# Routing one-hot lanes: work for some token tiles divided between VectorE and ScalarE, with new negated operands and semaphore counts

A Trainium2 kernel in raw Bass, reviewed for correctness before it was run.

## The reference

~~~python
import numpy as np
import jax
import jax.numpy as jnp
def _softmax(x, axis=-1):
    return jax.nn.softmax(x, axis=axis)
def _gelu(x):
    return jax.nn.gelu(x, approximate=True)
def _silu(x):
    return jax.nn.silu(x)
def _sigmoid(x):
    return jax.nn.sigmoid(x)
def _layernorm(x, axis=-1, eps=1e-05):
    m = jnp.mean(x, axis=axis, keepdims=True)
    v = jnp.var(x, axis=axis, keepdims=True)
    return (x - m) / jnp.sqrt(v + eps)
def _scatter_add(tgt, idx, src, axis=0):
    return tgt.at[idx].add(src)
def _segment_sum(src, seg, n):
    return jax.ops.segment_sum(src, seg, n)
kernel_name = 'mk_prb_d1_jaxref_r4_9857e3'
def setup_inputs(seed: int=0):
    np.random.seed(seed)
    _w = jnp.asarray
    def _L0_attn_setup():
        import jax, jax.numpy as jnp
        import numpy as np
        import math
        DIM, NHEAD, WINDOW = (256, 16, 128)
        DK = DIM // NHEAD
        key = jax.random.key(seed)
        k1, k2, k3 = jax.random.split(key, 3)
        x = jax.random.normal(k1, (4, 512, DIM), dtype=jnp.float32)
        w_qkv = jax.random.normal(k2, (3 * DIM, DIM), dtype=jnp.float32) * (1.0 / math.sqrt(DIM))
        w_proj = jax.random.normal(k3, (DIM, DIM), dtype=jnp.float32) * (1.0 / math.sqrt(DIM))
        return {'x': x, 'w_qkv': w_qkv, 'w_proj': w_proj}
    _L0_attn_in = _L0_attn_setup()
    def _L0_ffn_setup():
        import jax, jax.numpy as jnp
        import numpy as np
        B, S, H, I, E, K = (2, 128, 256, 128, 64, 8)
        key = jax.random.key(seed)
        ks = jax.random.split(key, 8)
        return {'hidden_states': jax.random.normal(ks[0], (B, S, H), dtype=jnp.float32), 'router_w': jax.random.normal(ks[1], (H, E), dtype=jnp.float32) * 0.02, 'shared_gate_w': jax.random.normal(ks[2], (H, I), dtype=jnp.float32) * 0.02, 'shared_up_w': jax.random.normal(ks[3], (H, I), dtype=jnp.float32) * 0.02, 'shared_down_w': jax.random.normal(ks[4], (I, H), dtype=jnp.float32) * 0.02, 'expert_gate_k': jax.random.normal(ks[5], (E, H, I), dtype=jnp.float32) * 0.02, 'expert_up_k': jax.random.normal(ks[6], (E, H, I), dtype=jnp.float32) * 0.02, 'expert_down_k': jax.random.normal(ks[7], (E, I, H), dtype=jnp.float32) * 0.02}
    _L0_ffn_in = _L0_ffn_setup()
    _d = {'L0_attn_x': _L0_attn_in['x'], 'L0_attn_w_qkv': _L0_attn_in['w_qkv'], 'L0_attn_w_proj': _L0_attn_in['w_proj'], 'L0_ffn_router_w': _L0_ffn_in['router_w'], 'L0_ffn_shared_gate_w': _L0_ffn_in['shared_gate_w'], 'L0_ffn_shared_up_w': _L0_ffn_in['shared_up_w'], 'L0_ffn_shared_down_w': _L0_ffn_in['shared_down_w'], 'L0_ffn_expert_gate_k': _L0_ffn_in['expert_gate_k'], 'L0_ffn_expert_up_k': _L0_ffn_in['expert_up_k'], 'L0_ffn_expert_down_k': _L0_ffn_in['expert_down_k']}
    _x0 = _d['L0_attn_x']
    _d['L0_attn_x'] = jax.random.normal(jax.random.fold_in(jax.random.key(seed), 1), (4, 1024, 256), dtype=_x0.dtype)
    del _x0
    return _d
def reference(L0_attn_x, L0_attn_w_qkv, L0_attn_w_proj, L0_ffn_router_w, L0_ffn_shared_gate_w, L0_ffn_shared_up_w, L0_ffn_shared_down_w, L0_ffn_expert_gate_k, L0_ffn_expert_up_k, L0_ffn_expert_down_k):
    def _L0_attn_ref(x, w_qkv, w_proj):
        import jax, jax.numpy as jnp
        import numpy as np
        import math
        DIM, NHEAD, WINDOW = (256, 16, 128)
        DK = DIM // NHEAD
        B, T, C = x.shape
        qkv = jnp.einsum('btc,oc->bto', x, w_qkv)
        q, k, v = jnp.split(qkv, 3, axis=-1)
        def heads(t):
            return t.reshape(B, T, NHEAD, DK).transpose(0, 2, 1, 3)
        q, k, v = (heads(q), heads(k), heads(v))
        attn = jnp.einsum('bhqd,bhkd->bhqk', q, k) / math.sqrt(DK)
        idx = jnp.arange(T)
        mask = jnp.abs(idx[None, :] - idx[:, None]) > WINDOW
        attn = jnp.where(mask[None, None], -1000000000.0, attn)
        p = jax.nn.softmax(attn, axis=-1)
        out = jnp.einsum('bhqk,bhkd->bhqd', p, v)
        out = out.transpose(0, 2, 1, 3).reshape(B, T, C)
        return jnp.einsum('btc,oc->bto', out, w_proj)
    def _L0_ffn_ref(hidden_states, router_w, shared_gate_w, shared_up_w, shared_down_w, expert_gate_k, expert_up_k, expert_down_k):
        import jax, jax.numpy as jnp
        import numpy as np
        B, S, H, I, E, K = (2, 128, 256, 128, 64, 8)
        logits = jnp.einsum('bsh,he->bse', hidden_states.astype(jnp.float32), router_w)
        affinity = jax.nn.sigmoid(logits)
        top_scores, top_idx = jax.lax.top_k(affinity, K)
        top_w = top_scores / (jnp.sum(top_scores, axis=-1, keepdims=True) + 1e-09)
        one_hot = jax.nn.one_hot(top_idx, E, dtype=top_w.dtype)
        router_mask = jnp.einsum('bske,bsk->bse', one_hot, top_w).astype(hidden_states.dtype)
        shared = jnp.einsum('bsi,ih->bsh', jax.nn.silu(hidden_states @ shared_gate_w) * (hidden_states @ shared_up_w), shared_down_w)
        gate_out = jnp.einsum('bsh,ehi->bsei', hidden_states, expert_gate_k)
        up_out = jnp.einsum('bsh,ehi->bsei', hidden_states, expert_up_k)
        expert_act = jax.nn.silu(gate_out) * up_out
        routed = jnp.einsum('bsei,eih->bsh', expert_act * router_mask[..., None], expert_down_k)
        return shared + routed
    x = L0_attn_x
    xn = _layernorm(x, axis=-1)
    x = x + _L0_attn_ref(xn, L0_attn_w_qkv, L0_attn_w_proj) + _L0_ffn_ref(xn, L0_ffn_router_w, L0_ffn_shared_gate_w, L0_ffn_shared_up_w, L0_ffn_shared_down_w, L0_ffn_expert_gate_k, L0_ffn_expert_up_k, L0_ffn_expert_down_k)
    return x
_drawn_inputs = setup_inputs
def setup_inputs(seed=0):
    import zlib
    import numpy as np
    out = dict(_drawn_inputs(seed))
    spreads = {}
    factors = {'L0_ffn_router_w': 8.0,
     'L0_ffn_shared_gate_w': 4.846,
     'L0_ffn_shared_up_w': 4.784,
     'L0_ffn_shared_down_w': 4.809,
     'L0_ffn_expert_gate_k': 8.0,
     'L0_ffn_expert_up_k': 8.0,
     'L0_ffn_expert_down_k': 8.0}
    for name, (base, spread) in spreads.items():
        noise = np.random.default_rng([zlib.crc32(name.encode()), seed]).standard_normal(out[name].shape)
        drawn = base * np.exp(spread * noise) if base else spread * noise
        out[name] = jnp.asarray(drawn.astype(out[name].dtype))
    for name, factor in factors.items():
        out[name] = (out[name] * factor).astype(out[name].dtype)
    return out
~~~

## The kernel before

This version passed the check below.

Parts that the change does not touch are left out, as marked.

~~~python
from contextlib import ExitStack
from itertools import count
import numpy as np
import concourse.bass as bass
from concourse import mybir
F32 = mybir.dt.float32
BF16 = mybir.dt.bfloat16
F16 = mybir.dt.float16
I32 = mybir.dt.int32
ALU = mybir.AluOpType
ACT = mybir.ActivationFunctionType
AX = mybir.AxisListType
P = 128
B, T, D = 4, 1024, 256
NTOK = B * T
NTILE = NTOK // P
NH, DK = 16, 16
TT = T // P
NE, K, I = 64, 8, 128
EPS = 1e-5
MAGIC = float(0x5F3759DF)
NEG = -1.0e30
CH = 512
NCH = NTOK // CH
TPC = CH // P
NSPLIT = 3
NQK, NROWS = 3, 3
Q_RUNS, K_RUNS = ((0, 3, 0), (3, 2, 1), (5, 1, 2)), ((0, 3, 0), (3, 2, 0), (5, 1, 0))
KS = 6 * DK
KM = KS + 2
NU = B * NH
HG = 4
NG = NU // HG
NQ = 2
GPB = NG // B
NB_ROUTED = (NTOK * K) // P + NE
W_COL = D
ROW = D + NE
WCOLS = 2 * 2 * I + D
XR = 16
WR = 16
WARM = 8
YR = 4
MB = 3
HIGH = NTOK // 2 - 1
MINE = float(1 << 20)
IOTA = 6 * P + 2 * MB
VALUE = IOTA + NB_ROUTED
NCONST = VALUE + NTILE
LAG = 2
CUT = TT // 2 + 1
PARTS = (0, CUT), (CUT, TT)
PACK, PACK_BITS = 4, 6
WORD = (1 << (PACK * PACK_BITS)) - 1
NUMBER = count()
# ... lines 56 to 63 left out
def project(nc, ctx, x, w_qk, w_vr, w_exp, c_f32, keep):
    q_d, k_d, rows_d = keep["q_d"], keep["k_d"], keep["rows_d"]
    ident, cb, v_sb, banks, res = keep["ident"], keep["cb"], keep["v_sb"], keep["banks"], keep["res"]
    consts, chosen, base, slot, iota, xT_all = keep["routing"]
    before, ones_b = cb[:, P:2 * P], cb[:, 2 * P:3 * P]
    def sb(name, shape, dt=F32):
        return ctx.enter_context(nc.sbuf_tensor(name, shape, dt))
    def sem(name):
        return ctx.enter_context(nc.semaphore(name))
# ... lines 73 to 85 left out
    XT, QK, VR, CNT = 0, 2, 5, 7
    EACH = 3
    NITEM = 4 * NCH
    BETWEEN = EACH * NCH + 1
# ... lines 90 to 104 left out
    weights_ready, rows_ready = sem("weights_ready"), sem("rows_ready")
    def reach(engine, semaphore, value):
        if value > 0:
            engine.wait_ge(semaphore, value)
    HALF = TPC // 2
    def load_half(queue, half, semaphore):
# ... lines 111 to 143 left out
    def scalar(act):
# ... lines 145 to 147 left out
        def take_vr(c, t):
# ... lines 149 to 151 left out
            if t == 0:
                reach(act, aff_ready, c - 1)
            nc.scalar.activation(ex[:, c % 2, t, :], banks[VR + t % 2][:, D:D + NE], ACT.Exp, scale=-1.0
                                 ).then_inc(vr_free, 1)
        def add_one(c):
            act.wait_ge(vr_free, (c + 1) * TPC)
            nc.scalar.activation(ex[:, c % 2, :, :], ex[:, c % 2, :, :], ACT.Copy, bias=1.0).then_inc(ex_ready, 1)
        def take_hi(n):
# ... lines 160 to 163 left out
            nc.scalar.activation(parts[:, c % 2, o, 0, :], banks[QK + n % NQK][:, :], ACT.Copy,
                                 scale=0.25 if o < 2 else 1.0).then_inc(hi_ready, 1)
        def take_mid(n):
            c, o = divmod(n, 4)
# ... lines 168 to 200 left out
    def gpsimd(pool):
# ... lines 202 to 206 left out
        for c in range(NCH):
# ... lines 208 to 212 left out
            nc.gpsimd.tensor_tensor(weights[:, :, :], aff[:, c % 2, :, :],
                                    chosen[:, (c + 1) * TPC:(c + 2) * TPC, :], ALU.mult
                                    ).then_inc(weights_ready, 1)
            pool.wait_ge(weights_ready, c + 1)
            nc.gpsimd.tensor_tensor(rows[:, c % NROWS, :, W_COL:W_COL + NE], weights[:, :, :],
                                    rsum[:, c % 2, 1, :].unsqueeze(2).to_broadcast([P, TPC, NE]),
                                    ALU.mult).then_inc(rows_ready, 1)
            low(items(c)[EACH - 1])
        for n in range(EACH * NCH, NITEM):
            low(n)
    def vector(dve):
# ... lines 224 to 239 left out
        def means(c):
            _, w = columns(c)
            var.wait()
            var.done(nc.vector.tensor_scalar(small[:, 5, w], small[:, 0, w], 0.5, None, ALU.mult))
            var.done(nc.vector.tensor_tensor(small[:, 1, w], small[:, 1, w], small[:, 1, w], ALU.mult))
            var.done(nc.vector.tensor_scalar(small[:, 2, w], small[:, 2, w], 1.0 / D, EPS, ALU.mult, ALU.add))
        def variance(c):
            _, w = columns(c)
            var.wait()
            var.done(nc.vector.scalar_tensor_tensor(small[:, 3, w], small[:, 1, w], 0.25, small[:, 2, w],
                                                    ALU.mult, ALU.add))
        def halve(c):
            _, w = columns(c)
            var.wait()
            var.done(nc.vector.tensor_scalar(small[:, 7, w].bitcast(I32), small[:, 3, w].bitcast(I32), 1, None,
                                             ALU.logical_shift_right))
        def guess(c):
            _, w = columns(c)
            var.wait()
            var.done(nc.vector.tensor_scalar(small[:, 6, w].bitcast(I32), small[:, 7, w].bitcast(I32), -1.0, MAGIC,
                                             ALU.mult, ALU.add))
        ROOT = 6, 4, 6, 9
        def square(c, n):
            _, w = columns(c)
            var.wait()
            var.done(nc.vector.tensor_tensor(small[:, 7, w], small[:, ROOT[n], w], small[:, ROOT[n], w], ALU.mult))
        def error(c):
            _, w = columns(c)
            var.wait()
            var.done(nc.vector.scalar_tensor_tensor(small[:, 8, w], small[:, 7, w], -0.5, small[:, 3, w],
                                                    ALU.mult, ALU.mult))
        def better(c, n):
            _, w = columns(c)
            var.wait()
            var.done(nc.vector.scalar_tensor_tensor(small[:, ROOT[n + 1], w], small[:, 8, w], 1.5,
                                                    small[:, ROOT[n], w], ALU.add, ALU.mult))
        def roots(c):
            sums(c)
# ... lines 278 to 285 left out
        def normalise(c):
# ... lines 287 to 291 left out
            for t in range(TPC):
                at = columns(c)[0] + t
                done = nc.vector.tensor_scalar(rows[:, c % NROWS, t, 0:D], res[:, c * TPC + t, :],
                                               small[:, 5, at:at + 1], small[:, 9, at:at + 1],
                                               ALU.subtract, ALU.mult)
                if c == 0:
                    done.then_inc(tile_normal, 1)
            if c > 0:
                done.then_inc(xn_ready, 1)
        def leave(n):
# ... lines 302 to 304 left out
            nc.vector.scalar_tensor_tensor(rest[:, n % NQK, :], banks[QK + n % NQK][:, :], 0.25 if o < 2 else 1.0,
                                           parts[:, c % 2, o, 0, :], ALU.mult, ALU.subtract
                                           ).then_inc(rest_ready, 1)
        left["leave"] = leave
# ... lines 309 to 322 left out
        def choose(c):
            cho.wait()
            nc.vector.tensor_scalar(chosen[:, (c + 1) * TPC:(c + 2) * TPC, :], marked[:, :, :], 0.0, None,
                                    ALU.is_lt).then_inc(chosen_ready, 1)
            cho.done(nc.vector.tensor_scalar(rsum[:, c % 2, 0, :], rsum[:, c % 2, 0, :], 1e-9, None, ALU.add))
        def share(c):
            cho.wait()
# ... lines 330 to 342 left out
        dve.wait_ge(consts_in, 16)
        nc.vector.tensor_copy(iota[:, :], consts[:, IOTA:IOTA + NB_ROUTED])
        nc.vector.memset(base[:, 1, :], 0.0).then_inc(dve_c, 1)
        moments(1)
# ... lines 347 to 474 left out
            "vr_free": vr_free, "count_read": count_read, "lo_ready": lo_ready, "rows_ready": rows_ready,
            "counted": dve_c, "late_items": range(BETWEEN, NITEM)}
    return (sync, scalar, gpsimd, vector, tensor), left
def load_weights(sp, keep, w_exp, e):
    place = e % WR
    sp.dma_start(keep["wb"][:, place * WCOLS:(place + 1) * WCOLS], w_exp[e, :, :]).then_inc(keep["w_in"][place], 16)
def fields(engine, table, n, at, most):
    regs = [engine.alloc_register(f"entry_{next(NUMBER)}") for k in range(n)]
    engine.load(regs, table[0:1, bass.ds(at, n)])
    return [bass.RuntimeValue.of_register_unchecked(reg, min_val=0, max_val=most) for reg in regs]
def unpack(words, k, most):
    word = words[k // PACK]
    return ((word >> (PACK_BITS * (k % PACK))) & ((1 << PACK_BITS) - 1)).with_bounds(min_val=0, max_val=most)
def expert_of(words, k):
    return unpack(words, k, NE - 1)
def place_of(words, k):
    word = words[k // PACK]
    return ((word >> (PACK_BITS * (k % PACK))) & (WR - 1)).with_bounds(min_val=0, max_val=WR - 1)
def route(nc, ctx, keep, w_exp, left):
    meta_d = keep["meta_d"]
    consts, chosen, base, slot, iota, xT_all = keep["routing"]
    meta, packed, idx8, slot_ids, banks = (keep[name] for name in ("meta", "packed", "idx8", "slot_ids", "banks"))
    ident, res, w_sh, ends_row = keep["ident"], keep["res"], keep["w_sh"], keep["ends_row"]
    def sb(name, shape, dt=F32):
        return ctx.enter_context(nc.sbuf_tensor(name, shape, dt))
    def sem(name):
        return ctx.enter_context(nc.semaphore(name))
    HB = 3
    hot_b = left["rows"].rearrange("p n t c -> p (n t c)").bitcast(F16).rearrange("p (n k b) -> p n k b", n=HB, k=K)
    hot_l = sb("hot_lanes", [P, HB, K, P], F16)
    hot_v = [tile.bitcast(F16).rearrange("p (k l) -> p k l", k=K) for tile in
             (consts[:, 0:K * P // 2], *(chosen.rearrange("p n e -> p (n e)")[:, h * K * P:(h + 1) * K * P]
                                         for h in range(2)))]
    gate = left["wqk"]
    aT = left["both"].rearrange("p a c t e -> p a (c t e)")
    place_i = left["two"].rearrange("p a t e -> p a (t e)").bitcast(I32)
    place_2 = keep["wp"].rearrange("p h c -> p (h c)").bitcast(F16).rearrange("p (a x two) -> p a x two", a=2, two=2)
    free = left["wvr"].rearrange("p h c -> p (h c)")
    top8 = free[:, 0:NTILE * K].rearrange("p (n k) -> p n k", k=K)
    blk = free[:, NTILE * K:NTILE * K + 4 * NE].rearrange("p (k e) -> p k e", e=NE)
    junk = free[:, NTILE * K + 4 * NE:NTILE * K + 5 * NE]
    blk_i = free[:, NTILE * K + 5 * NE:NTILE * K + 6 * NE].bitcast(I32)
    upper = slot_ids.bitcast(F32)
    cols = sb("cols", [P, MB])
    meta_c = sb("meta_c", [P, MB], I32)
    unused = sb("unused", [P, NB_ROUTED], F16)
    value = consts[:, VALUE:VALUE + NTILE]
    IDLE = NTOK // 2 // P
    dve_r, meta_ready, meta_out, meta_in = sem("dve_r"), sem("meta_ready"), sem("meta_out"), sem("meta_in")
    lanes_ready, lanes_scaled, blocks_ready, hot_used, tokens_ready, packed_ready = (
        sem("lanes_ready"), sem("lanes_scaled"), sem("blocks_ready"), sem("hot_used"), sem("tokens_ready"),
        sem("packed_ready"))
    parts_out, rows_out, shared_in = (keep[name] for name in ("parts_out", "rows_out", "shared_in"))
    unused_ready = sem("unused_ready")
    gu_ready, gate_ready, act_ready, x_put, y_ready, y_taken, tick = (
        sem("gu_ready_s"), sem("gate_ready_s"), sem("act_ready_s"),
        sem("x_put"), sem("y_ready_s"), sem("y_taken_s"), sem("route_tick"))
    rest_ready, vr_free, count_read, lo_ready, rows_ready, counted = (
        left[name] for name in ("rest_ready", "vr_free", "count_read", "lo_ready", "rows_ready", "counted"))
    G, NUMS, U, Y = 0, 2, 4, 6
    def sync(sp):
        for j in range(2):
            sp.wait_ge(parts_out[j], 16 * 16 * (NCH // 2))
        for e in range(WARM):
            load_weights(sp, keep, w_exp, e)
        sp.wait_ge(meta_ready, 1)
        sp.dma_start(meta_d.rearrange("o (c p) -> p (o c)", p=P), meta_c[:, :],
                     allow_slow_non_contiguous=True).then_inc(meta_out, 16)
        sp.wait_ge(meta_out, 16)
        sp.dma_start(meta[:, :], meta_d).then_inc(meta_in, 16)
        sp.wait_ge(gu_ready, NCH)
        for e in range(WARM, WR):
            load_weights(sp, keep, w_exp, e)
    def vector(dve):
        chain = Chain(dve, dve_r)
        dve.wait_ge(counted, NCH + 1)
        def product(c):
            dve.wait_ge(gate_ready, c + 1)
            if c > 1:
                dve.wait_ge(y_ready, (c - 1) * 2)
            nc.vector.tensor_tensor(aT[:, c % 2, :], gate[:, c % 2, :], banks[U + c % 2], ALU.mult
                                    ).then_inc(act_ready, 1)
        chain.done(nc.vector.tensor_scalar(blk_i[:, :], base[:, NCH + 1, :], float(P - 1), None, ALU.add))
        chain.wait()
        chain.done(nc.vector.tensor_scalar(blk_i[:, :], blk_i[:, :], 7, None, ALU.logical_shift_right))
        chain.wait()
        nblk, ends, some, one = (blk[:, k, :] for k in range(4))
        starts = nblk
        chain.done(nc.vector.tensor_copy(nblk, blk_i[:, :]))
        chain.done(nc.vector.memset(one, 1.0))
        chain.wait()
        chain.done(nc.vector.tensor_tensor_scan(ends, one, nblk, 0.0, ALU.mult, ALU.add))
        chain.done(nc.vector.tensor_scalar(some, nblk, 0.0, None, ALU.is_gt))
        chain.wait()
        chain.done(nc.vector.tensor_tensor(starts, ends, nblk, ALU.subtract))
        chain.wait()
        chain.done(nc.vector.tensor_scalar(starts, starts, float(P), 1.0, ALU.mult, ALU.add))
        chain.wait()
        leave, late = left["leave"], iter(left["late_items"])
        leave(next(late))
        mine = slot[:, TPC:, :]
        chain.done(nc.vector.tensor_tensor(mine, mine, starts.unsqueeze(1).to_broadcast([P, NTILE, NE]), ALU.add))
        chain.wait()
        dve.wait_ge(rows_ready, NCH)
        leave(next(late))
        leave(next(late))
        for n in range(NTILE):
            chain.done(nc.vector.max(top8[:, n, :], slot[:, TPC + n, :]))
            if n in (NTILE // 2 - 1, NTILE - 1):
                leave(next(late))
        chain.wait()
        chain.done(nc.vector.tensor_scalar(idx8[:, :, :], top8[:, :, :], -(MINE + 1.0), None, ALU.add))
        chain.wait()
        flat = idx8.rearrange("p n k -> p (n k)")
        chain.done(nc.vector.tensor_scalar(place_i[:, 0, :], flat, P - 1, None, ALU.bitwise_and))
        chain.done(nc.vector.tensor_scalar(place_i[:, 1, :], flat, 7, None, ALU.logical_shift_right))
        chain.wait()
        chain.done(nc.vector.tensor_copy(place_2[:, :, :, :],
                                         place_i[:, :, :].unsqueeze(3).to_broadcast([P, 2, NTILE * K, 2])))
        for n in late:
            leave(n)
        chain.wait()
        def one_hot(hot, which, n, width):
            numbers = iota[:, 0:width].rearrange("p (x two) -> p x two", two=2).unsqueeze(1)
            places = place_2[:, which, n * K:(n + 1) * K, :].unsqueeze(2)
            shape = [P, K, width // 2, 2]
            return nc.vector.tensor_tensor(hot.rearrange("p k (x two) -> p k x two", two=2),
                                           numbers.to_broadcast(shape), places.to_broadcast(shape), ALU.is_equal)
        def table():
            for c in range(MB):
                chain.done(nc.vector.scalar_tensor_tensor(
                    junk[:, :], ends, consts[:, 6 * P + c:6 * P + c + 1], one, ALU.is_le, ALU.mult,
                    accum_out=cols[:, c:c + 1]))
                chain.wait()
            chain.done(nc.vector.tensor_scalar(meta_c[:, :], cols[:, :], float(NE - 1), None, ALU.min))
            chain.done(nc.vector.tensor_copy(ends_row[:, :], ends[0:1, :]))
            chain.wait()
            dve.sem_inc(meta_ready, 1)
        for n in range(NTILE):
            c, t = divmod(n, TPC)
            if n >= HB:
                dve.wait_ge(lanes_scaled, n - HB + 1)
            one_hot(hot_l[:, n % HB, :, :], 0, n, P).then_inc(lanes_ready, 1)
            if n >= HB:
                dve.wait_ge(hot_used, n - HB + 1)
            elif n == 0:
                for j in range(NROWS):
                    dve.wait_ge(rows_out[j], 16 * len(range(j, NCH, NROWS)))
            one_hot(hot_b[:, n % HB, :, :], 1, n, NB_ROUTED).then_inc(blocks_ready, 1)
            if n == 0:
                product(0)
            if t == 1 and c + 1 < NCH:
                product(c + 1)
            if n == TPC - 1:
                nc.vector.tensor_scalar(unused[:, :], iota[:, :], ends[:, NE - 1:NE], float(IDLE), ALU.is_ge,
                                        ALU.mult).then_inc(unused_ready, 1)
                table()
        dve.wait_ge(tokens_ready, 1)
        nums = [banks[NUMS + k][:, 0:NB_ROUTED] for k in range(2)]
        chain.done(nc.vector.tensor_scalar(upper[:, :], nums[1], 0.5, float(HIGH), ALU.is_gt, ALU.mult))
        chain.wait()
        chain.done(nc.vector.tensor_tensor(upper[:, :], upper[:, :], nums[0], ALU.add))
        chain.wait()
        chain.done(nc.vector.tensor_tensor(slot_ids[:, :], upper[:, :], nums[1], ALU.add))
        chain.wait()
    def gpsimd(pool):
        parts = meta.rearrange("o (w k) -> o w k", k=PACK)
        pool.wait_ge(meta_in, 16)
        pool.sem_inc(tick, 1)
        nc.gpsimd.tensor_copy(packed[:, :], parts[:, :, PACK - 1]).then_inc(packed_ready, 1)
        for k in range(PACK - 2, -1, -1):
            done = 2 * (PACK - 2 - k) + 1
            pool.wait_ge(packed_ready, done)
            pool.sem_inc(tick, 1)
            nc.gpsimd.tensor_scalar(packed[:, :], packed[:, :], float(1 << PACK_BITS), None, ALU.mult
                                    ).then_inc(packed_ready, 1)
            pool.wait_ge(packed_ready, done + 1)
            pool.sem_inc(tick, 1)
            nc.gpsimd.tensor_tensor(packed[:, :], packed[:, :], parts[:, :, k], ALU.add
                                    ).then_inc(packed_ready, 1)
    def scalar(act):
        def silu(c):
            act.wait_ge(gu_ready, c + 1)
            if c > 1:
                act.wait_ge(act_ready, c - 1)
            nc.scalar.activation(gate[:, c % 2, :], banks[G + c % 2], ACT.Silu).then_inc(gate_ready, 1)
        def put(c, h):
            n = c * TPC + 2 * h
            act.wait_ge(y_taken, (c - 1) * 2 + h + 1)
            nc.scalar.copy(banks[Y + h], res[:, n:n + 2, :].rearrange("p n c -> p (n c)")).then_inc(x_put, 1)
        def take(c):
            for h in range(2):
                n = c * TPC + 2 * h
                act.wait_ge(y_ready, c * 2 + h + 1)
                nc.scalar.copy(res[:, n:n + 2, :].rearrange("p n c -> p (n c)"), banks[Y + h]
                               ).then_inc(y_taken, 1)
            if c + 1 < NCH:
                for h in range(2):
                    put(c + 1, h)
        def scale(n):
            act.wait_ge(lanes_ready, n + 1)
            if n >= HB:
                act.wait_ge(hot_used, n - HB + 1)
            nc.scalar.activation(hot_v[n % HB], hot_l[:, n % HB, :, :], ACT.Copy, scale=value[:, n:n + 1]
                                 ).then_inc(lanes_scaled, 1)
        silu(0)
        silu(1)
        for n in range(NTILE):
            c, t = divmod(n, TPC)
            scale(n)
            if t == 0 and 0 < c and c + 1 < NCH:
                silu(c + 1)
            if t == 1:
                take(c)
    def gate_up(pe, c, part):
        if c > 1 and part == 0:
            pe.wait_ge(act_ready, c - 1)
        for h in range(2):
            w = h * 2 * I + part * I
            last = nc.tensor.matmul(banks[(G, U)[part] + c % 2], w_sh[:, w:w + I],
                                    xT_all[:, h, c * CH:(c + 1) * CH], start=(h == 0), stop=(h == 1))
        if part == 1:
            last.then_inc(gu_ready, 1)
    def ahead(pe):
        pe.wait_ge(shared_in, 16)
        gate_up(pe, 0, 0)
    def tensor(pe):
        def down(c, h):
            pe.wait_ge(act_ready, c + 1)
            if c > 0:
                pe.wait_ge(x_put, (c - 1) * 2 + h + 1)
            for t in (2 * h, 2 * h + 1):
                out = banks[Y + h][:, (t % 2) * D:(t % 2 + 1) * D]
# ... lines 708 to 713 left out
        def hots(n):
            bank = NUMS + n // (NTILE // 2)
            pe.wait_ge(blocks_ready, n + 1)
            pe.wait_ge(lanes_scaled, n + 1)
            for k in range(K):
                done = nc.tensor.matmul(banks[bank][:, 0:NB_ROUTED], hot_v[n % HB][:, k, :], hot_b[:, n % HB, k, :],
                                        start=(n % (NTILE // 2) == 0 and k == 0),
                                        stop=(n % (NTILE // 2) == NTILE // 2 - 1 and k == K - 1),
                                        skip_group_check=True)
            if n == 2 * TPC:
                pe.wait_ge(unused_ready, 1)
                done = nc.tensor.matmul(banks[NUMS][:, 0:NB_ROUTED], iota[0:1, 0:P], unused[0:1, :], start=False,
                                        stop=False, skip_group_check=True)
            done.then_inc(hot_used, 1)
        pe.wait_ge(rest_ready, 30)
        gate_up(pe, 0, 1)
# ... lines 730 to 735 left out
        for n in range(NTILE):
# ... lines 737 to 740 left out
            if t >= 2 and c + 1 < NCH:
                down(c + 1, t - 2)
        pe.wait_ge(hot_used, NTILE)
        pe.sem_inc(tokens_ready, 1)
    return (sync, scalar, gpsimd, vector, tensor), ahead
LOADS = 1 + len(K_RUNS)
# ... lines 747 to 757 left out
def opening_tiles(nc, ctx):
    def sb(name, shape, dt=F32):
        return ctx.enter_context(nc.sbuf_tensor(name, shape, dt))
    def sem(name):
        return ctx.enter_context(nc.semaphore(name))
# ... lines 763 to 771 left out
def experts(nc, ctx, keep, w_exp):
# ... lines 773 to 775 left out
    def sb(name, shape, dt=F32):
        return ctx.enter_context(nc.sbuf_tensor(name, shape, dt))
    def sem(name):
        return ctx.enter_context(nc.semaphore(name))
    def sems(name, n):
        return [sem(f"{name}{i}") for i in range(n)]
    NW, NX, NB, LEAD, XLEAD = 4, 4, 4, 4, 6
# ... lines 783 to 795 left out
    PX, GU, Y = 0, 2, 6
    LAST = NB_ROUTED // XR - 1
    OPEN = NB_ROUTED - HG * TT
    ALONE = OPEN + XLEAD
    TURN = HG * (CUT + 1)
# ... lines 801 to 811 left out
    def exists(i, r):
        return not isinstance(i, int) or i * XR + r < NB_ROUTED
    def reach(engine, semaphore, i, n):
        if not first(i) or n > 0:
            engine.wait_ge(semaphore, i * XR + n)
    def every(engine, step):
# ... lines 818 to 822 left out
    with nc.Block() as block:
# ... lines 824 to 848 left out
        def _(pool):
            def step(i, q):
                if not first(i) or q > 1:
                    pool.wait_ge(ys_ready, i * (2 * XR) + (q - 1) * XR)
                    pool.sem_inc(tick, 1)
# ... lines 854 to 856 left out
                for r in range(XR):
                    if not first(i) or q > 0:
                        pool.wait_ge(ys_ready, i * (2 * XR) + (q * XR + r - XR + 1))
                        pool.sem_inc(tick, 1)
                    nc.gpsimd.indirect_dma_start(
                        out=xb[:, r, :], out_offset=None, in_=rows_d,
                        in_offset=bass.IndirectOffsetOnAxis(ap=idx_ring[:, q, r:r + 1], axis=0)
                    ).then_inc(x_in[r], 16)
# ... lines 865 to 931 left out
        def _(act):
# ... lines 933 to 951 left out
            def step(i):
                words = fields(act, packed, XR // PACK + 2, i * (XR // PACK), WORD)
                for r in range(XR):
                    if exists(i, r + LEAD - 1):
                        silu(i, r + LEAD - 1)
                    if r % 2 == 0 and (not first(i) or r > 0):
                        store(i, r)
                    if exists(i, r + XLEAD):
# ... lines 960 to 973 left out
        def _(dve):
            def product(i, r):
                dve.wait_ge(gate_ready, i * XR + r + 1)
                if not first(i) or r - NB + 1 > 0:
                    dve.wait_ge(y_ready, i * XR + (r - NB + 2))
                nc.vector.tensor_tensor(aT[:, r % NB, :], gate[:, r % NB, :], banks[GU + r % NB][:, P:2 * P], ALU.mult
                                        ).then_inc(act_ready, 1)
            def take_y(i, r, e):
                if r % 2 == 0 and (not first(i) or r >= 2 * YR):
                    dve.wait_ge(y_out[r // 2 % YR], i * (16 * XR // (2 * YR)) + 16 * (r // (2 * YR)))
                dve.wait_ge(y_ready, i * XR + r + 2)
                nc.vector.tensor_scalar(ys[:, r // 2 % YR, r % 2, :], banks[Y + r % 2][:, 0:D],
                                        xb[:, r % XR, bass.ds(e + W_COL, 1)], None, ALU.mult).then_inc(ys_ready, 1)
            def step(i):
                words = fields(dve, packed, XR // PACK, i * (XR // PACK), WORD)
# ... lines 989 to 1029 left out
def attend(nc, ctx, keep, onorm, sums, w_proj, out):
# ... lines 1031 to 1034 left out
    def sb(name, shape, dt=F32):
        return ctx.enter_context(nc.sbuf_tensor(name, shape, dt))
    def sem(name):
        return ctx.enter_context(nc.semaphore(name))
    def sems(name, n):
        return [sem(f"{name}{i}") for i in range(n)]
    LA = TT
    HT = TT // 2
    HTOK = HT * P
# ... lines 1044 to 1049 left out
    LUMP = 2
    NP = 2 * LUMP
# ... lines 1052 to 1057 left out
    RING = 3
# ... lines 1059 to 1065 left out
    TURN, PROJ = S1, 2
    BEGIN = 2
    NCOPIED = TT - BEGIN
    DIVIDED_AHEAD = 4
# ... lines 1070 to 1074 left out
    def is_first(g):
        return isinstance(g, int) and g == 0
    def reach(engine, semaphore, value):
        if not isinstance(value, int) or value > 0:
            engine.wait_ge(semaphore, value)
    def q_ahead(g, j):
        ahead, i = divmod(j + LA, TT)
        return None if isinstance(g, int) and g + ahead >= NG else (ahead, i)
    NAHEAD = HG * TT
    LATE_AT, EARLY_AT = 0, 5
    TURNS_AT, TAKES_AT = (1, 3), ((2, 1), (4, 1))
    ENTRY = {}
# ... lines 1087 to 1096 left out
    TAKEN, COPIED = {}, {}
    for entry_of, entry in sorted(ENTRY.items(), key=lambda item: item[1]):
        TAKEN[entry] = NAHEAD + 1 + sum(n < entry for key, n in ENTRY.items() if key[0] == "max")
        COPIED[entry] = sum(n < entry for key, n in ENTRY.items() if key[0] != "max")
    TURNED = {entry for key, entry in ENTRY.items() if key[0] != "max"}
    def is_last(g):
# ... lines 1103 to 1118 left out
    SUMS = {(1, 0): (1, 0), (1, 2): (1, 1), (2, 0): (1, 2), (2, 1): (1, 3), (2, 3): (1, 4),
            (5, 0): (0, 0), (5, 2): (0, 1), (6, 0): (0, 2), (6, 1): (0, 3), (6, 3): (0, 4)}
    LAST_SUM = {NCOPIED + 4 + 2 * part: part for part in range(5)}
    with nc.Block() as block:
        @block.sync
        def _(sp):
# ... lines 1125 to 1130 left out
            def group(g):
                q = g % 2
                if not is_first(g) and not is_last(g):
                    sp.wait_ge(s2_ready, g * (HG * TT))
                    load_stacks(sp, keep, g + 1, 1 - q, 1)
                maxima(q, 1, ENTRY["late", g])
                if g < NG - 2:
                    sp.wait_ge(s2_ready, g * (HG * TT) + HG * (HT + 1))
                    load_stacks(sp, keep, g + 2, q, 0)
                if not is_last(g):
                    maxima(1 - q, 0, ENTRY["early", g])
            sp.dma_start(keep["wp"][:, :, :], w_proj).then_inc(keep["wp_in"], 16)
# ... lines 1143 to 1149 left out
        def _(pe):
# ... lines 1151 to 1193 left out
            def turn_outputs(g, half):
# ... lines 1195 to 1198 left out
                last.then_inc(outs_turned, 1)
            def lump(g, first, between=None):
                pe.wait_ge(p_ready, g * (HG * TT) + HG * (first + LUMP))
                for j in range(first, first + LUMP):
                    before_values(g, j)
                    for part in range(2):
                        values(j, part)
                    if j == first and between is not None:
                        turn_maxima(*between)
            def before_values(g, j):
# ... lines 1209 to 1220 left out
            def step(g, b, q, j):
# ... lines 1222 to 1224 left out
                if j == CUT - 1:
                    pe.wait_ge(nrow_in[1], g * (16 * HG) + 16 * HG)
                if ahead is not None:
                    i = ahead[1]
                    carry, qq = divmod(q + ahead[0], 2)
                    if i in (0, 3):
                        pe.wait_ge(qk_in[qq][i // 3], (b + carry) * (16 * LOADS) + 16 * LOADS)
                before = (g, j - LUMP) if j > 0 else (g - 1, TT - LUMP)
                exists = j % LUMP == 0 and (j > 0 or not is_first(g))
                for hh in range(HG):
                    scores_k(g, q, j, hh)
                    if ahead is not None:
                        scores_q(g, qq, i, hh)
                late = (g * 2 + 2, 1, ENTRY["late", g])
                if exists:
                    lump(*before, between=late if j == LATE_AT else None)
                elif j == LATE_AT:
                    turn_maxima(*late)
                if j in TURNS_AT and not is_first(g):
                    turn_outputs(g - 1, TURNS_AT.index(j))
                if j == EARLY_AT and not is_last(g):
                    turn_maxima(g * 2 + 3, 0, ENTRY["early", g])
                if is_last(g) and j >= BEGIN:
# ... lines 1248 to 1289 left out
        def _(act):
# ... lines 1291 to 1315 left out
            def copy_outputs(g, half):
                act.wait_ge(pv_done, g * TT + (HT + 1, TT)[half])
                if not is_first(g):
                    act.wait_ge(outs_turned, g * 2 - 1 + half)
                nc.scalar.copy(oT[:, half * HTOK:(half + 1) * HTOK], banks[OB + half]).then_inc(o_read, 1)
# ... lines 1321 to 1326 left out
            def group(g):
                for j in range(TT):
                    for hh in range(HG):
                        exponentials(g, j, hh)
                        if not is_first(g) and (j, hh) == (0, 0):
                            split_late(g - 1)
                        if not is_first(g) and (j, hh) in TAKES_AT:
                            take_outputs(g - 1, TAKES_AT.index((j, hh)))
                        if hh == 1:
                            if j == 1 and not is_first(g):
                                copy_outputs(g - 1, 1)
                                copy_values(g, 1)
                            if j == 5 and not (isinstance(g, int) and g == NG - 1):
                                act.wait_ge(pv_done, g * TT + HT)
                                copy_values(g + 1, 0)
                            if j == 7:
                                copy_outputs(g, 0)
                    if j == LATE_AT:
                        copy_maxima(g, 1, ENTRY["late", g])
                    if j == EARLY_AT and not is_last(g):
                        copy_maxima(g + 1, 0, ENTRY["early", g])
                    if j == 2 and not is_first(g):
                        copy_slots(g, 1)
                    if j == 6 and not is_last(g):
                        copy_slots(g + 1, 0)
            for h in range(2):
# ... lines 1353 to 1368 left out
        def _(dve):
# ... lines 1370 to 1396 left out
            def divide(k):
# ... lines 1398 to 1402 left out
                nc.vector.tensor_tensor(o, o, rec[:, b, tiles, :].unsqueeze(3).to_broadcast([P, 2, GPB * HG, DK]),
                                        ALU.mult).then_inc(divided, 1)
            def copy_turned(n):
                if n > 1:
# ... lines 1407 to 1437 left out
            def group(g):
                for j in range(TT):
                    for hh in range(HG):
                        if not is_last(g):
                            maxima(g, j, hh)
                        if not is_first(g) and (j, hh) == (0, 1):
# ... lines 1444 to 1469 left out
        def _(pool):
            PACE, EARLY = HG * TT // (2 * K), 2
# ... lines 1472 to 1493 left out
def build(nc, x, w_qk, w_vr, w_proj, w_exp, c_f32, out):
    with ExitStack() as ctx:
        def sb(name, shape, dt=F32):
            return ctx.enter_context(nc.sbuf_tensor(name, shape, dt))
        def dram(name, shape, dt=F32):
            return nc.dram_tensor(name, shape, dt, kind="Internal").ap()
        psum = ctx.enter_context(nc.psum_tensor("psum", [P, 8, 512], F32))
        keep = {
# ... lines 1502 to 1516 left out
            "qk_in": [[ctx.enter_context(nc.semaphore(f"qk_in{q}{half}")) for half in range(2)] for q in range(NQ)],
            "y_out": [ctx.enter_context(nc.semaphore(f"y_out{r}")) for r in range(YR)],
            "parts_out": [ctx.enter_context(nc.semaphore(f"parts_out{j}")) for j in range(2)],
            "rows_out": [ctx.enter_context(nc.semaphore(f"rows_out{j}")) for j in range(NROWS)],
            "wp_in": ctx.enter_context(nc.semaphore("wp_in")),
            "shared_in": ctx.enter_context(nc.semaphore("shared_in")),
            "w_in": [ctx.enter_context(nc.semaphore(f"wb_in{i}")) for i in range(WR)],
# ... lines 1524 to 1528 left out
        with ExitStack() as routing:
            def rt(name, shape, dt=F32):
                return routing.enter_context(nc.sbuf_tensor(name, shape, dt))
# ... lines 1532 to 1581 left out
def kernel(L0_attn_x, L0_attn_w_qkv, L0_attn_w_proj, L0_ffn_router_w, L0_ffn_shared_gate_w,
# ... lines 1583 to 1603 left out
    ins = [nc.dram_tensor("in_" + k, a.shape, mybir.dt.from_np(a.dtype), kind="ExternalInput").ap()
           for k, a in arrays.items()]
    out = nc.dram_tensor("out", (NTILE, P, D), F32, kind="ExternalOutput").ap()
# ... lines 1607 to 1610 left out
~~~

## The change

The routing stage builds, for each of 32 token tiles, a one-hot matrix of lanes on VectorE, which ScalarE then scales by the token value for the matmul. The change relieves VectorE of the lane one-hot for five tiles listed in `FAR`. For those, ScalarE is to form `(iota - lane)^2` with `ACT.Square` and a negated lane as bias, then `Relu(value - value * square)`, which leaves the value at the matching lane and zero elsewhere. VectorE prepares the negated lanes and values once, and the waits on `lanes_ready` are reduced by the number of tiles it no longer produces.

~~~diff
--- before.py
+++ after.py
@@ -498,9 +498,9 @@
     def sb(name, shape, dt=F32):
         return ctx.enter_context(nc.sbuf_tensor(name, shape, dt))
     def sem(name):
         return ctx.enter_context(nc.semaphore(name))
-    HB = 3
+    HB, FAR = 3, (1, 9, 17, 25, 29)
     hot_b = left["rows"].rearrange("p n t c -> p (n t c)").bitcast(F16).rearrange("p (n k b) -> p n k b", n=HB, k=K)
     hot_l = sb("hot_lanes", [P, HB, K, P], F16)
     hot_v = [tile.bitcast(F16).rearrange("p (k l) -> p k l", k=K) for tile in
              (consts[:, 0:K * P // 2], *(chosen.rearrange("p n e -> p (n e)")[:, h * K * P:(h + 1) * K * P]
@@ -518,8 +518,10 @@
     cols = sb("cols", [P, MB])
     meta_c = sb("meta_c", [P, MB], I32)
     unused = sb("unused", [P, NB_ROUTED], F16)
     value = consts[:, VALUE:VALUE + NTILE]
+    lane_back, value_back = sb("lane_back", [P, NTILE * K]), sb("value_back", [P, NTILE])
+    back_ready, far_ready = sem("back_ready"), sem("far_ready")
     IDLE = NTOK // 2 // P
     dve_r, meta_ready, meta_out, meta_in = sem("dve_r"), sem("meta_ready"), sem("meta_out"), sem("meta_in")
     lanes_ready, lanes_scaled, blocks_ready, hot_used, tokens_ready, packed_ready = (
         sem("lanes_ready"), sem("lanes_scaled"), sem("blocks_ready"), sem("hot_used"), sem("tokens_ready"),
@@ -531,8 +533,10 @@
         sem("x_put"), sem("y_ready_s"), sem("y_taken_s"), sem("route_tick"))
     rest_ready, vr_free, count_read, lo_ready, rows_ready, counted = (
         left[name] for name in ("rest_ready", "vr_free", "count_read", "lo_ready", "rows_ready", "counted"))
     G, NUMS, U, Y = 0, 2, 4, 6
+    def fars(n):
+        return sum(m <= n for m in FAR)
     def sync(sp):
         for j in range(2):
             sp.wait_ge(parts_out[j], 16 * 16 * (NCH // 2))
         for e in range(WARM):
@@ -556,8 +560,9 @@
                                     ).then_inc(act_ready, 1)
         chain.done(nc.vector.tensor_scalar(blk_i[:, :], base[:, NCH + 1, :], float(P - 1), None, ALU.add))
         chain.wait()
         chain.done(nc.vector.tensor_scalar(blk_i[:, :], blk_i[:, :], 7, None, ALU.logical_shift_right))
+        nc.vector.tensor_scalar(value_back[:, :], value[:, :], -1.0, None, ALU.mult).then_inc(back_ready, 1)
         chain.wait()
         nblk, ends, some, one = (blk[:, k, :] for k in range(4))
         starts = nblk
         chain.done(nc.vector.tensor_copy(nblk, blk_i[:, :]))
@@ -590,8 +595,9 @@
         chain.done(nc.vector.tensor_scalar(place_i[:, 1, :], flat, 7, None, ALU.logical_shift_right))
         chain.wait()
         chain.done(nc.vector.tensor_copy(place_2[:, :, :, :],
                                          place_i[:, :, :].unsqueeze(3).to_broadcast([P, 2, NTILE * K, 2])))
+        nc.vector.tensor_scalar(lane_back[:, :], place_i[:, 0, :], -1.0, None, ALU.mult).then_inc(back_ready, 1)
         for n in late:
             leave(n)
         chain.wait()
         def one_hot(hot, which, n, width):
@@ -611,11 +617,12 @@
             chain.wait()
             dve.sem_inc(meta_ready, 1)
         for n in range(NTILE):
             c, t = divmod(n, TPC)
-            if n >= HB:
-                dve.wait_ge(lanes_scaled, n - HB + 1)
-            one_hot(hot_l[:, n % HB, :, :], 0, n, P).then_inc(lanes_ready, 1)
+            if n not in FAR:
+                if n >= HB:
+                    dve.wait_ge(lanes_scaled, n - HB + 1)
+                one_hot(hot_l[:, n % HB, :, :], 0, n, P).then_inc(lanes_ready, 1)
             if n >= HB:
                 dve.wait_ge(hot_used, n - HB + 1)
             elif n == 0:
                 for j in range(NROWS):
@@ -671,13 +678,25 @@
             if c + 1 < NCH:
                 for h in range(2):
                     put(c + 1, h)
         def scale(n):
-            act.wait_ge(lanes_ready, n + 1)
+            act.wait_ge(lanes_ready, n + 1 - fars(n))
             if n >= HB:
                 act.wait_ge(hot_used, n - HB + 1)
             nc.scalar.activation(hot_v[n % HB], hot_l[:, n % HB, :, :], ACT.Copy, scale=value[:, n:n + 1]
                                  ).then_inc(lanes_scaled, 1)
+        def far(n):
+            act.wait_ge(back_ready, 2)
+            if n >= HB:
+                act.wait_ge(lanes_scaled, n - HB + 1)
+            for k in range(K):
+                nc.scalar.activation(hot_l[:, n % HB, k, :], iota[:, 0:P], ACT.Square,
+                                     bias=lane_back[:, n * K + k:n * K + k + 1]).then_inc(far_ready, 1)
+            act.wait_ge(far_ready, K * fars(n))
+            if n >= HB:
+                act.wait_ge(hot_used, n - HB + 1)
+            nc.scalar.activation(hot_v[n % HB], hot_l[:, n % HB, :, :], ACT.Relu, bias=value[:, n:n + 1],
+                                 scale=value_back[:, n:n + 1]).then_inc(lanes_scaled, 1)
         silu(0)
         silu(1)
         for n in range(NTILE):
             c, t = divmod(n, TPC)
~~~

## The check

The check is the build for the chip, then a run in the instruction-level simulator with its race detector on. The run must end, and the outputs must be finite and agree with the reference within bounds. The ways it can end:

A. it passes
B. a data race: two accesses to the same memory (SBUF, PSUM or DRAM) that nothing orders, a PSUM bank conflict among them
C. a semaphore race: a wait that different increments can meet, or an increment or clear that is not ordered with a wait and can change what the wait sees
D. deadlock or hang: instructions wait on each other for ever, whether the build finds the cycle, the simulator stops, or the run times out
E. NaN or inf turns up in an output or on the way
F. wrong values: finite, but they differ from the reference by more than the check allows
G. a read of memory that was never written or still holds another tile's data, or an access out of bounds
H. the build refuses the kernel: no space, an operand or instruction that the hardware rules do not allow, or a check of the builder such as low-precision accumulation
I. the chip stops the program with an error

## The review, before the run

**Who produces and who consumes `hot_l` (least trust).** VectorE now writes `hot_l[:, n % HB, :, :]` only under `if n not in FAR:`. The replacement writer is `far(n)`, defined in `scalar`. The last hunk ends with the unchanged lines `silu(0)`, `silu(1)`, `for n in range(NTILE):`, `c, t = divmod(n, TPC)`. The next line in the loop is still `scale(n)`, called for every tile. No line shown calls `far`, so tiles 1, 9, 17, 25 and 29 have no producer on either engine.

**Tile 1 with numbers.**
- `scale(1)` waits `lanes_ready >= 1 + 1 - fars(1) = 1`. Tile 0 alone meets that.
- It then reads `hot_l[:, 1, :, :]` through `ACT.Copy`.
- The first VectorE write to slot 1 is tile 4. That write waits `lanes_scaled >= 4 - 3 + 1 = 2`, so it comes after `scale(1)` finishes.
- `hot_lanes` is a fresh `sb(...)` allocation beside the still-live tensors in `left`. No line shown writes slot 1 earlier.

So the read is certainly of bytes this tensor never received. The simulator holds NaN there.

**Later skipped tiles.** Tile 9 reads slot 0 with tile 6's lanes. Tile 17 reads slot 2 with tile 14's, tile 25 slot 1 with tile 22's, and tile 29 slot 2 with tile 26's. These would be finite but wrong token lists if tile 1 did not stop the run first.

**Races and deadlock.**
- `lanes_ready` reaches 27. `scale(31)` asks for 32 - 5 = 27, so nothing hangs.
- `lanes_scaled` still rises once per tile, so PE's `lanes_scaled >= n + 1` and VectorE's `n - HB + 1` are all met.
- Stale reads are ordered with their neighbours. `scale(9)` waits for `lanes_ready >= 8`, which covers tile 6. Tile 12 rewrites slot 0 after `lanes_scaled >= 10`, which includes `scale(9)`.
- Reuse of `hot_v` is still held by `hot_used`.
- `back_ready` is incremented twice and never awaited, and `far_ready` is never touched. Both are harmless.

**New VectorE operations.**
- `value_back` reads `consts` at column 1094 onward. `hot_v[0]` covers columns 0 to 511, so there is no overlap.
- `lane_back` reads `place_i[:, 0, :]` after a `chain.wait()` that covers its writer. Its shape of 256 columns matches `NTILE * K`.

**Numerics of the unused function.** The largest square is 127² = 16129, inside fp16 range. At distance 1, `value - value` is exactly zero, and beyond that it is negative and Relu clears it. The formula `func(scale * in + bias)` agrees with the Trainium skill's "ScalarE: Activation LUTs". The idea is sound; it simply never executes.

**Space.** The additions are 1024 + 128 bytes per partition and two semaphores. The total in use is not visible, so a build refusal is a small risk.

**PSUM.** Bank use is unchanged, as are the `start` flags of the `NUMS` groups.

**How it shows.** The earliest faulty event is ScalarE reading an unwritten slot of `hot_l`. It may be reported as that read, or as NaN in the result of the same instruction. If the allocation happened to reuse written bytes, the read would be of another tile's data.

Chances: A 2%, B 3%, C 1%, D 1%, E 34%, F 7%, G 49%, H 2%, I 1%.

Forecast: G.

## The result

The version read memory that it had not written, or went out of bounds.

~~~text
RuntimeError: Attempt to read data for sbuf tensor hot_lanes (id: 33) accessed memory that's uninitialized
~~~

## The repair

A later version passed the same check. Against the failing version:

~~~diff
--- before.py
+++ after.py
@@ -493,19 +493,19 @@
 def route(nc, ctx, keep, w_exp, left):
     meta_d = keep["meta_d"]
     consts, chosen, base, slot, iota, xT_all = keep["routing"]
     meta, packed, idx8, slot_ids, banks = (keep[name] for name in ("meta", "packed", "idx8", "slot_ids", "banks"))
     ident, res, w_sh, ends_row = keep["ident"], keep["res"], keep["w_sh"], keep["ends_row"]
     def sb(name, shape, dt=F32):
         return ctx.enter_context(nc.sbuf_tensor(name, shape, dt))
     def sem(name):
         return ctx.enter_context(nc.semaphore(name))
-    HB, FAR = 3, (1, 9, 17, 25, 29)
+    HB, FAR = 3, (3, 7, 11, 19, 27)
     hot_b = left["rows"].rearrange("p n t c -> p (n t c)").bitcast(F16).rearrange("p (n k b) -> p n k b", n=HB, k=K)
     hot_l = sb("hot_lanes", [P, HB, K, P], F16)
     hot_v = [tile.bitcast(F16).rearrange("p (k l) -> p k l", k=K) for tile in
              (consts[:, 0:K * P // 2], *(chosen.rearrange("p n e -> p (n e)")[:, h * K * P:(h + 1) * K * P]
                                          for h in range(2)))]
     gate = left["wqk"]
     aT = left["both"].rearrange("p a c t e -> p a (c t e)")
     place_i = left["two"].rearrange("p a t e -> p a (t e)").bitcast(I32)
     place_2 = keep["wp"].rearrange("p h c -> p (h c)").bitcast(F16).rearrange("p (a x two) -> p a x two", a=2, two=2)
@@ -694,19 +694,22 @@
             act.wait_ge(far_ready, K * fars(n))
             if n >= HB:
                 act.wait_ge(hot_used, n - HB + 1)
             nc.scalar.activation(hot_v[n % HB], hot_l[:, n % HB, :, :], ACT.Relu, bias=value[:, n:n + 1],
                                  scale=value_back[:, n:n + 1]).then_inc(lanes_scaled, 1)
         silu(0)
         silu(1)
         for n in range(NTILE):
             c, t = divmod(n, TPC)
-            scale(n)
+            if n in FAR:
+                far(n)
+            else:
+                scale(n)
             if t == 0 and 0 < c and c + 1 < NCH:
                 silu(c + 1)
             if t == 1:
                 take(c)
     def gate_up(pe, c, part):
         if c > 1 and part == 0:
             pe.wait_ge(act_ready, c - 1)
         for h in range(2):
             w = h * 2 * I + part * I
~~~

## Which parts matter

Each of these was run through the same check:

- only the part of the repair at lines 703 to 703 (from `scale(n)`) of the failing version: passed the check

## Why

**The fault.** The change splits the production of `hot_l` but adds only one half of the split. On VectorE, `if n not in FAR:` now guards `one_hot(hot_l[:, n % HB, :, :], 0, n, P).then_inc(lanes_ready, 1)`, so tiles 1, 9, 17, 25 and 29 are no longer written there. The new writer, `far(n)`, is defined inside `scalar`, but the loop there still calls `scale(n)` for every tile. `far` is never called, so those five tiles have no producer.

**How the message arises.** `hot_l` has three slots, picked by `n % HB`, and is allocated in `route` under the name `hot_lanes`.

- Tile 0 goes to slot 0, and `scale(0)` reads it after `lanes_ready >= 1`.
- `scale(1)` waits `act.wait_ge(lanes_ready, n + 1 - fars(n))`, that is 2 - 1 = 1. Tile 0's increment already meets this.
- `scale(1)` then reads slot 1. VectorE skipped tile 1, and its next tile for that slot is tile 4.
- Tile 4 waits `lanes_scaled >= 4 - 3 + 1 = 2`, so it is written only after `scale(0)` and `scale(1)` have finished.

The read therefore precedes every write to slot 1, whatever the engines' timing. This is the only read of unwritten bytes. Tile 2 fills slot 2, and `scale(2)` waits for `lanes_ready >= 3 - 1 = 2`, which includes it. The message names only the tensor, but the count leaves no other instruction.

The semaphores give no sign of the fault. `lanes_ready` ends at 27, and `scale(31)` asks for 32 - 5 = 27. The lowered waits were fitted to a dispatch that is missing, so nothing stalls and the stale slots are read in good order.

Behind the first failure stand four silent ones. Tiles 9, 17, 25 and 29 would read the lanes of tiles 6, 14, 22 and 26.

**The repair.** The hunk at `scale(n)` replaces it with `if n in FAR: far(n)` and `else: scale(n)`. For a tile in `FAR`, ScalarE then writes all K lanes of its slot itself. It waits for its own writes with `act.wait_ge(far_ready, K * fars(n))` and only then reads them in the `ACT.Relu` activation.

That hunk alone, with the original `FAR` of (1, 9, 17, 25, 29), passed the check. It cures the fault: the missing producer now runs, and the outputs agree with the reference.

The new tuple `(3, 7, 11, 19, 27)` has no part in the cure. Taken alone (not run), it would probably silence this message, because tiles 0, 1 and 2 would fill all three slots first. `scale(3)` would then wait for `lanes_ready >= 4 - 1 = 3` and read tile 0's lanes in slot 0. Tiles 7, 11, 19 and 27 would likewise read tiles 4, 8, 16 and 24.

**What is not settled.** Nothing shows why the tuple was changed. Nothing shows how far the stale lanes alone would move the outputs, since the run stopped at the first read.

## On a chip

Yes, going by the code alone (not run on a chip): `scale(1)` would scale whatever bytes slot 1 of `hot_lanes` held, and the four later tiles would scale another tile's lanes. The `NUMS` sums, and through them `slot_ids`, would be built from these. None of the lane semaphores would stall, so nothing in this hand-off would flag it; what the later gathers would do with wrong `slot_ids` is not shown.

## The review in hindsight

The review found the fault and chose the right letter. The deciding step was asking who replaces VectorE as producer: "The next line in the loop is still `scale(n)`, called for every tile." From there it counted `scale(1)`'s wait down to 1, and placed tile 4's write after it through `lanes_scaled >= 2`. That made the early read certain and not a matter of timing.

It also told apart tile 1, whose slot was never written, from the four later tiles, which would read stale but written lanes. That separation supports G over F. Its remark "The idea is sound; it simply never executes" is borne out by the run in which the dispatch alone, with the original `FAR`, passed.

The 34% left on E was hedging over whether the read or the resulting NaN is reported first. The read was.

## What to carry to other kernels

When a change takes work away from one engine for some trips and defines a helper to do it on another, find the line that calls the helper before checking its arithmetic. A wait lowered to match the skipped increments lets the consumer run on without the data, so final semaphore totals that balance do not show that a producer exists. In a freshly allocated ring of slots, count the first trip that uses each slot: there a missing producer gives an unwritten read, while on later trips, where an earlier one wrote the slot, it leaves an older tile's data.
